# Starting the first self-attention unit from half of its row maxima: schedule, negated-max path and score waits

A Trainium2 kernel in raw Bass, reviewed for correctness before it was run.

## The reference

~~~python
import numpy as np
import jax
import jax.numpy as jnp
def _softmax(x, axis=-1):
    return jax.nn.softmax(x, axis=axis)
def _gelu(x):
    return jax.nn.gelu(x, approximate=True)
def _silu(x):
    return jax.nn.silu(x)
def _sigmoid(x):
    return jax.nn.sigmoid(x)
def _layernorm(x, axis=-1, eps=1e-05):
    m = jnp.mean(x, axis=axis, keepdims=True)
    v = jnp.var(x, axis=axis, keepdims=True)
    return (x - m) / jnp.sqrt(v + eps)
def _scatter_add(tgt, idx, src, axis=0):
    return tgt.at[idx].add(src)
def _segment_sum(src, seg, n):
    return jax.ops.segment_sum(src, seg, n)
kernel_name = 'mk_pixart_resid_d1_seqx_r4_b2ca75'
def setup_inputs(seed: int=0):
    np.random.seed(seed)
    _w = jnp.asarray
    def _rec_inputs():
        import jax
        import jax.numpy as jnp
        _rk = jax.random.key(seed)
        x = -0.0002928 + 1 * jax.random.normal(jax.random.fold_in(_rk, 1), (2, 1024, 256), jnp.float32)
        _lenS = 1024 - jax.random.randint(jax.random.fold_in(_rk, 7), (2,), 0, max(1, 1024 // 4) + 1, jnp.int32)
        _lenS2 = 77 - jax.random.randint(jax.random.fold_in(_rk, 8), (2,), 0, max(1, 77 // 4) + 1, jnp.int32)
        cond_1024 = 0.000887014 + 1.03683 * jax.random.normal(jax.random.fold_in(_rk, 11), (2, 256), jnp.float32)
        _ctx_1024P = jax.random.normal(jax.random.fold_in(_rk, 12), (2, 16, 256), jnp.float32)
        _ctx_1024c = jax.random.dirichlet(jax.random.fold_in(_rk, 512), 0.3 * jnp.ones((16,), jnp.float32), (2, 77))
        _ctx_1024t = jnp.einsum('bsk,bkd->bsd', _ctx_1024c, _ctx_1024P)
        _ctx_1024t = _ctx_1024t * jax.lax.rsqrt(jnp.mean(jnp.square(_ctx_1024t)) + 1e-12) * 0.953939
        ctx_1024 = -0.000761806 + 0.999296 * (_ctx_1024t + 0.3 * jax.random.normal(jax.random.fold_in(_rk, 612), (2, 77, 256), jnp.float32))
        return (x, cond_1024, ctx_1024)
    x, cond_1024, ctx_1024 = _rec_inputs()
    def _L0_xcond_setup():
        import jax, jax.numpy as jnp
        import numpy as np
        import math
        B, S, CTX, D, H, DH = (2, 512, 64, 256, 16, 64)
        INNER = H * DH
        DFF = 4 * D
        def layernorm(x, eps=1e-05):
            m = jnp.mean(x, axis=-1, keepdims=True)
            v = jnp.var(x, axis=-1, keepdims=True)
            return (x - m) * jax.lax.rsqrt(v + eps)
        def adaln(x, t, w, b):
            emb = t @ w + b
            scale, shift = jnp.split(emb, 2, axis=-1)
            return layernorm(x) * (1.0 + scale) + shift
        def mha(xq, ctx, wq, wk, wv, wo, bo):
            b, sq, _ = xq.shape
            sk = ctx.shape[1]
            q = (xq @ wq).reshape(b, sq, H, DH).transpose(0, 2, 1, 3)
            k = (ctx @ wk).reshape(b, sk, H, DH).transpose(0, 2, 1, 3)
            v = (ctx @ wv).reshape(b, sk, H, DH).transpose(0, 2, 1, 3)
            scores = jnp.einsum('bhqd,bhkd->bhqk', q, k) / math.sqrt(DH)
            attn = jax.nn.softmax(scores, axis=-1)
            out = jnp.einsum('bhqk,bhkd->bhqd', attn, v)
            out = out.transpose(0, 2, 1, 3).reshape(b, sq, INNER)
            return out @ wo + bo
        def glu_ff(x, w1, b1, w2, b2):
            u = x @ w1 + b1
            a, gate = jnp.split(u, 2, axis=-1)
            return a * jax.nn.gelu(gate, approximate=False) @ w2 + b2
        key = jax.random.key(seed)
        ks = jax.random.split(key, 24)
        s = 1.0 / math.sqrt(D)
        def n(k, shape, scale=1.0):
            return jax.random.normal(k, shape, dtype=jnp.float32) * scale
        return {'x': n(ks[0], (B, S, D)), 't': n(ks[1], (B, 1, D)), 'context': n(ks[2], (B, CTX, D)), 'attn1_wq': n(ks[3], (D, INNER), s), 'attn1_wk': n(ks[4], (D, INNER), s), 'attn1_wv': n(ks[5], (D, INNER), s), 'attn1_wo': n(ks[6], (INNER, D), s), 'attn1_bo': n(ks[7], (D,), 0.01), 'attn2_wq': n(ks[8], (D, INNER), s), 'attn2_wk': n(ks[9], (D, INNER), s), 'attn2_wv': n(ks[10], (D, INNER), s), 'attn2_wo': n(ks[11], (INNER, D), s), 'attn2_bo': n(ks[12], (D,), 0.01), 'ff_w1': n(ks[13], (D, 2 * DFF), s), 'ff_b1': n(ks[14], (2 * DFF,), 0.01), 'ff_w2': n(ks[15], (DFF, D), 1.0 / math.sqrt(DFF)), 'ff_b2': n(ks[16], (D,), 0.01), 'norm1_w': n(ks[17], (D, 2 * D), s), 'norm1_b': n(ks[18], (2 * D,), 0.01), 'norm2_w': n(ks[19], (D, 2 * D), s), 'norm2_b': n(ks[20], (2 * D,), 0.01), 'norm3_w': n(ks[21], (D, 2 * D), s), 'norm3_b': n(ks[22], (2 * D,), 0.01)}
    _L0_xcond_all = _L0_xcond_setup()
    _L0_xcond_in = {k: v for k, v in _L0_xcond_all.items() if k in ('attn1_wq', 'attn1_wk', 'attn1_wv', 'attn1_wo', 'attn1_bo', 'attn2_wq', 'attn2_wk', 'attn2_wv', 'attn2_wo', 'attn2_bo', 'ff_w1', 'ff_b1', 'ff_w2', 'ff_b2', 'norm1_w', 'norm1_b', 'norm2_w', 'norm2_b', 'norm3_w', 'norm3_b')}
    del _L0_xcond_all
    def _L0_ffn_setup():
        import jax, jax.numpy as jnp
        import numpy as np
        EPS = 1e-05
        def rmsnorm(x):
            return x * jax.lax.rsqrt(jnp.mean(x * x, axis=-1, keepdims=True) + EPS)
        def act_quant(x):
            scale = 127.0 / jnp.clip(jnp.max(jnp.abs(x), axis=-1, keepdims=True), 1e-05)
            q = jnp.clip(jnp.round(x * scale), -128.0, 127.0) / scale
            return x + jax.lax.stop_gradient(q - x)
        def weight_quant(w):
            scale = 1.0 / jnp.clip(jnp.mean(jnp.abs(w)), 1e-05)
            q = jnp.clip(jnp.round(w * scale), -1.0, 1.0) / scale
            return w + jax.lax.stop_gradient(q - w)
        def bitlinear(x, w, b):
            xq = act_quant(rmsnorm(x))
            wq = weight_quant(w)
            return jnp.einsum('bsd,fd->bsf', xq, wq) + b
        key = jax.random.key(seed)
        k0, k1, k2 = jax.random.split(key, 3)
        B, S, D, F = (2, 2048, 256, 1024)
        x = jax.random.normal(k0, (B, S, D), dtype=jnp.float32)
        w1 = jax.random.normal(k1, (F, D), dtype=jnp.float32) * (1.0 / np.sqrt(D))
        b1 = jnp.zeros((F,), dtype=jnp.float32)
        w2 = jax.random.normal(k2, (D, F), dtype=jnp.float32) * (1.0 / np.sqrt(F))
        b2 = jnp.zeros((D,), dtype=jnp.float32)
        return {'x': x, 'w1': w1, 'b1': b1, 'w2': w2, 'b2': b2}
    _L0_ffn_all = _L0_ffn_setup()
    _L0_ffn_in = {k: v for k, v in _L0_ffn_all.items() if k in ('w1', 'b1', 'w2', 'b2')}
    del _L0_ffn_all
    return {'x': x, 'cond_1024': cond_1024, 'ctx_1024': ctx_1024, 'L0_xcond_attn1_wq': _L0_xcond_in['attn1_wq'], 'L0_xcond_attn1_wk': _L0_xcond_in['attn1_wk'], 'L0_xcond_attn1_wv': _L0_xcond_in['attn1_wv'], 'L0_xcond_attn1_wo': _L0_xcond_in['attn1_wo'], 'L0_xcond_attn1_bo': _L0_xcond_in['attn1_bo'], 'L0_xcond_attn2_wq': _L0_xcond_in['attn2_wq'], 'L0_xcond_attn2_wk': _L0_xcond_in['attn2_wk'], 'L0_xcond_attn2_wv': _L0_xcond_in['attn2_wv'], 'L0_xcond_attn2_wo': _L0_xcond_in['attn2_wo'], 'L0_xcond_attn2_bo': _L0_xcond_in['attn2_bo'], 'L0_xcond_ff_w1': _L0_xcond_in['ff_w1'], 'L0_xcond_ff_b1': _L0_xcond_in['ff_b1'], 'L0_xcond_ff_w2': _L0_xcond_in['ff_w2'], 'L0_xcond_ff_b2': _L0_xcond_in['ff_b2'], 'L0_xcond_norm1_w': _L0_xcond_in['norm1_w'], 'L0_xcond_norm1_b': _L0_xcond_in['norm1_b'], 'L0_xcond_norm2_w': _L0_xcond_in['norm2_w'], 'L0_xcond_norm2_b': _L0_xcond_in['norm2_b'], 'L0_xcond_norm3_w': _L0_xcond_in['norm3_w'], 'L0_xcond_norm3_b': _L0_xcond_in['norm3_b'], 'L0_ffn_w1': _L0_ffn_in['w1'], 'L0_ffn_b1': _L0_ffn_in['b1'], 'L0_ffn_w2': _L0_ffn_in['w2'], 'L0_ffn_b2': _L0_ffn_in['b2']}
def reference(x, cond_1024, ctx_1024, L0_xcond_attn1_wq, L0_xcond_attn1_wk, L0_xcond_attn1_wv, L0_xcond_attn1_wo, L0_xcond_attn1_bo, L0_xcond_attn2_wq, L0_xcond_attn2_wk, L0_xcond_attn2_wv, L0_xcond_attn2_wo, L0_xcond_attn2_bo, L0_xcond_ff_w1, L0_xcond_ff_b1, L0_xcond_ff_w2, L0_xcond_ff_b2, L0_xcond_norm1_w, L0_xcond_norm1_b, L0_xcond_norm2_w, L0_xcond_norm2_b, L0_xcond_norm3_w, L0_xcond_norm3_b, L0_ffn_w1, L0_ffn_b1, L0_ffn_w2, L0_ffn_b2):
    import jax
    import jax.numpy as jnp
    def _L0_xcond_ref(x, t, context, attn1_wq, attn1_wk, attn1_wv, attn1_wo, attn1_bo, attn2_wq, attn2_wk, attn2_wv, attn2_wo, attn2_bo, ff_w1, ff_b1, ff_w2, ff_b2, norm1_w, norm1_b, norm2_w, norm2_b, norm3_w, norm3_b):
        import jax, jax.numpy as jnp
        import numpy as np
        import math
        B, S, CTX, D, H, DH = (2, 512, 64, 256, 16, 64)
        INNER = H * DH
        DFF = 4 * D
        def layernorm(x, eps=1e-05):
            m = jnp.mean(x, axis=-1, keepdims=True)
            v = jnp.var(x, axis=-1, keepdims=True)
            return (x - m) * jax.lax.rsqrt(v + eps)
        def adaln(x, t, w, b):
            emb = t @ w + b
            scale, shift = jnp.split(emb, 2, axis=-1)
            return layernorm(x) * (1.0 + scale) + shift
        def mha(xq, ctx, wq, wk, wv, wo, bo):
            b, sq, _ = xq.shape
            sk = ctx.shape[1]
            q = (xq @ wq).reshape(b, sq, H, DH).transpose(0, 2, 1, 3)
            k = (ctx @ wk).reshape(b, sk, H, DH).transpose(0, 2, 1, 3)
            v = (ctx @ wv).reshape(b, sk, H, DH).transpose(0, 2, 1, 3)
            scores = jnp.einsum('bhqd,bhkd->bhqk', q, k) / math.sqrt(DH)
            attn = jax.nn.softmax(scores, axis=-1)
            out = jnp.einsum('bhqk,bhkd->bhqd', attn, v)
            out = out.transpose(0, 2, 1, 3).reshape(b, sq, INNER)
            return out @ wo + bo
        def glu_ff(x, w1, b1, w2, b2):
            u = x @ w1 + b1
            a, gate = jnp.split(u, 2, axis=-1)
            return a * jax.nn.gelu(gate, approximate=False) @ w2 + b2
        h1 = adaln(x, t, norm1_w, norm1_b)
        x = mha(h1, h1, attn1_wq, attn1_wk, attn1_wv, attn1_wo, attn1_bo) + x
        h2 = adaln(x, t, norm2_w, norm2_b)
        x = mha(h2, context, attn2_wq, attn2_wk, attn2_wv, attn2_wo, attn2_bo) + x
        h3 = adaln(x, t, norm3_w, norm3_b)
        x = glu_ff(h3, ff_w1, ff_b1, ff_w2, ff_b2) + x
        return x
    def _L0_ffn_ref(x, w1, b1, w2, b2):
        import jax, jax.numpy as jnp
        import numpy as np
        EPS = 1e-05
        def rmsnorm(x):
            return x * jax.lax.rsqrt(jnp.mean(x * x, axis=-1, keepdims=True) + EPS)
        def act_quant(x):
            scale = 127.0 / jnp.clip(jnp.max(jnp.abs(x), axis=-1, keepdims=True), 1e-05)
            q = jnp.clip(jnp.round(x * scale), -128.0, 127.0) / scale
            return x + jax.lax.stop_gradient(q - x)
        def weight_quant(w):
            scale = 1.0 / jnp.clip(jnp.mean(jnp.abs(w)), 1e-05)
            q = jnp.clip(jnp.round(w * scale), -1.0, 1.0) / scale
            return w + jax.lax.stop_gradient(q - w)
        def bitlinear(x, w, b):
            xq = act_quant(rmsnorm(x))
            wq = weight_quant(w)
            return jnp.einsum('bsd,fd->bsf', xq, wq) + b
        h = bitlinear(x, w1, b1)
        h = jax.nn.gelu(h, approximate=False)
        return bitlinear(h, w2, b2)
    x = x + _L0_xcond_ref(_layernorm(x, axis=-1), cond_1024[:, None, :], ctx_1024, L0_xcond_attn1_wq, L0_xcond_attn1_wk, L0_xcond_attn1_wv, L0_xcond_attn1_wo, L0_xcond_attn1_bo, L0_xcond_attn2_wq, L0_xcond_attn2_wk, L0_xcond_attn2_wv, L0_xcond_attn2_wo, L0_xcond_attn2_bo, L0_xcond_ff_w1, L0_xcond_ff_b1, L0_xcond_ff_w2, L0_xcond_ff_b2, L0_xcond_norm1_w, L0_xcond_norm1_b, L0_xcond_norm2_w, L0_xcond_norm2_b, L0_xcond_norm3_w, L0_xcond_norm3_b)
    x = x + _L0_ffn_ref(_layernorm(x, axis=-1), L0_ffn_w1, L0_ffn_b1, L0_ffn_w2, L0_ffn_b2)
    return x
_drawn_inputs = setup_inputs
def setup_inputs(seed=0):
    import zlib
    import numpy as np
    out = dict(_drawn_inputs(seed))
    spreads = {'L0_ffn_b1': (0.0, 0.336), 'L0_ffn_b2': (0.0, 0.344)}
    factors = {'L0_xcond_attn1_bo': 8.0,
     'L0_xcond_attn2_bo': 8.0,
     'L0_xcond_ff_b1': 8.0,
     'L0_xcond_ff_b2': 22.551,
     'L0_xcond_norm1_b': 6.012,
     'L0_xcond_norm2_b': 23.505,
     'L0_xcond_norm3_b': 8.0}
    for name, (base, spread) in spreads.items():
        noise = np.random.default_rng([zlib.crc32(name.encode()), seed]).standard_normal(out[name].shape)
        drawn = base * np.exp(spread * noise) if base else spread * noise
        out[name] = jnp.asarray(drawn.astype(out[name].dtype))
    for name, factor in factors.items():
        out[name] = (out[name] * factor).astype(out[name].dtype)
    return out
~~~

## The kernel before

This version passed the check below.

Parts that the change does not touch are left out, as marked.

~~~python
from collections import namedtuple
from contextlib import ExitStack
import concourse.bass as bass
from concourse import mybir
ALU = mybir.AluOpType
ACT = mybir.ActivationFunctionType
AX_X = mybir.AxisListType.X
F32 = mybir.dt.float32
F16 = mybir.dt.float16
BF16 = mybir.dt.bfloat16
P = 128
B, S, D = 2, 1024, 256
CTX = 77
H, DH = 16, 64
INNER = H * DH
F = 1024
KC = D // P
TPB = S // P
NT = B * TPB
NP = H // 2
FC = F // P
HALF = 512
TPH = HALF // P
VW = 2 * DH + 1
VP = VW + 1
WS = 64.0
RING = 4
SUM_AT = 5
CREDIT = 2
UNITS = B * NP
CROSS_REST = (True, True, True, True)
CROSS_SPLITS = {(4, 0): 7, (14, 0): 8, (14, 2): 9}
LATE_OUT = True
EPS = 1e-5
SMALL = 10
MAGIC = 1.5 * 2.0 ** 23
FLOOR = 1e-5 * EPS ** 0.5
SCALE = DH ** -0.5
QS, QM, KH, KL = range(4)
Q_HI, Q_LO, K_HI, K_LO = range(4)
SELF_UNIT = (
# ... lines 42 to 61 left out
SELF_LAGS = {"POOL": {"proj": 5, "norm1": 2, "lo": 1},
             "ACT": {"scores": -1, "row": 1, "hi": 2, "q": -2},
             "DVE": {"rest": -3, "v": -1, "k": 2}}
SELF_RESTS = (14,)
CROSS_UNIT = (
# ... lines 67 to 72 left out
LAGS = {"DVE": {"q": 3, "max": 1, "v": 3, "rest": 2},
# ... lines 74 to 76 left out
class Attention:
# ... lines 78 to 105 left out
    def rests(self, g, c):
        mine = self.rest_on_pool(g, c)
        return mine, sum(self.rest_on_pool(v, i) == mine for v in range(g + 1) for i in range(self.chunks)
                         if (v, i) <= (g, c))
class Schedule:
    def __init__(self, AT):
        self.AT, self.steps, self.last = AT, [], {}
        self.turn, self.outer, self.items = 0, 0, [0, 0]
        self.outer_banks = (2,)
    def bank(self, inner):
        if inner:
            self.turn += 1
            return (self.turn - 1) % 2
        self.outer += 1
        return self.outer_banks[self.outer % len(self.outer_banks)]
    def add(self, kind, ai=0, g=0, what=None, c=None, bank=None):
        if kind == "item":
            self.items[ai] += 1
            bank = bank or self.bank(what[0] in ("max", "row"))
        elif kind in ("proj", "normT") and bank is None:
            bank = self.bank(kind == "normT" and len(self.outer_banks) > 1)
        step = Step(kind, ai, g, what, c, bank, self.last.get(bank), self.items[ai])
        if bank is not None:
            self.last[bank] = step
        self.steps.append(step)
        return step
    def proj(self, ai, b, half, t, bank=None):
        return self.add("proj", ai, 8 * b + 4 * half + 3, (b, half, t), None, bank)
    def norm(self, kind, n, bank=None):
        return self.add(kind, 0, n, bank=bank)
    def extras(self, ai, g, c):
        tile = 2 * (g % 4)
# ... lines 138 to 203 left out
    def unit(self, a, g, slots):
        ai = a.ai
        for c in range(a.chunks + 1):
# ... lines 207 to 214 left out
            for v, what in todo[:cut]:
                self.add("item", ai, v, what)
            if c >= 1:
                self.add("values", ai, g, c=c - 1)
            for k, (v, what) in enumerate(todo[cut:]):
                if c == a.chunks and a.kt == 1 and g + 1 < UNITS and k == len(todo) - cut - 1:
                    self.add("scores", ai, g + 1, c=0)
                self.add("item", ai, v, what)
            if c == a.chunks and a.kt == 1 and g + 1 < UNITS and not todo:
                self.add("scores", ai, g + 1, c=0)
            self.extras(ai, g, c)
    def attention(self):
        a, x = self.AT
        m = [[("max", h, t, kh) for t in range(2 * TPH) for kh in range(2)] for h in range(2)]
        slots = [[] for _ in range(a.chunks + 1)]
        def put(table, slot, du, *items):
            table[slot] += [(du, i) for i in items]
        k = 8
        for i, n in enumerate((2, 1, 2, 1, 2)):
            put(slots, i, 0, *m[1][k:k + n])
            k += n
        first = [[(0, i) for i in m[1][3 * c:3 * c + 3]] for c in range(5)] + [[(0, m[1][15])], [(0, ("row", 1))]]
        first += [[] for _ in range(a.chunks - 6)]
        put(slots, 5, 0, ("row", 1))
        own = [len(s) for s in slots]
        for i, what in enumerate([("q", 0), ("q", 1), ("k", 0), ("k", 1)]):
            put(slots, i, 1, what)
        k = 0
        for i, n in ((6, 2), (7, 2), (8, 3), (9, 2), (10, 3), (11, 2), (12, 2)):
            put(slots, i, 1, *m[0][k:k + n])
            k += n
        put(slots, 5, 1, ("v", 0))
        put(slots, 7, 1, ("v", 1))
        put(slots, 13, 1, m[1][0], ("row", 0), m[1][1])
        for i in (14, 15, 16):
            put(slots, i, 1, *m[1][2 * (i - 13):2 * (i - 12)])
        put(slots, 14, 0, ("out", 0))
        put(slots, 16, 0, ("out", 1))
        first = [f + s[n:] for f, s, n in zip(first, slots, own)]
        def first_item(kind, i, bank):
            self.add("item", 0, 0, (kind, i), bank=bank)
        for t in range(TPB + 2):
            if t < TPB:
# ... lines 258 to 263 left out
                self.add("setup", what="keys")
            if t == 6:
                first_item("q", 0, 2)
            if t == 7:
                first_item("k", 0, 4)
        first_item("q", 1, 2)
        first_item("k", 1, 4)
        self.add("setup", what="tokens")
        self.add("setup", what="embed")
        self.add("split", c=2)
        self.add("split_low", c=2)
        self.add("split", c=3)
        for what in m[0]:
            self.add("item", 0, 0, what)
        self.add("setup", what="rows")
        self.add("item", 0, 0, ("row", 0))
        first_item("v", 0, 2)
        first_item("v", 1, 4)
        self.add("setup", what="columns")
        self.add("scores", 0, 0, c=0)
        self.self_at = len(self.steps)
        n = [[("max", h, t, 0) for t in range(2)] for h in range(2)]
        self.boundary = {2: [(0, ("q", 0))], 3: [(0, ("q", 1))], 4: [(0, ("k", 0))], 6: [(1, ("q", 0))],
                         7: [(1, ("q", 1))], 8: [(1, ("k", 0))], 9: [(0, n[0][0])], 10: [(0, n[0][1]), (0, n[1][0])],
                         11: [(0, ("row", 0)), (0, n[1][1])], 12: [(0, ("row", 1)), (0, ("v", 0))]}
        for g in range(UNITS):
            if g in (0, UNITS - 1):
                self.unit(a, g, slots if g else first)
            else:
                self.self_unit(a, g)
        self.add("scores", 1, 0, c=0)
        self.cross_at = len(self.steps)
        self.outer_banks = (2, 3)
        for g in range(UNITS):
            self.cross_unit(x, g, n)
        for c in range(x.chunks):
            if not any(s.kind == "values" and (s.ai, s.g, s.c) == (1, UNITS - 1, c) for s in self.steps):
                self.add("values", 1, UNITS - 1, c=c)
# ... lines 302 to 331 left out
def build(nc, x, cond, ctx_in, w, out):
    AT = [Attention(0, "self", S), Attention(1, "cross", CTX)]
    schedule = Schedule(AT)
    STEPS = schedule.attention()
    PROGRAM = {engine: schedule.program(engine) for engine in ("PE", "ACT", "POOL", "DVE")}
    FF_STEPS = schedule.feed_forward()
    es = ExitStack()
    with es:
        def sb(name, shape, dt):
            return es.enter_context(nc.sbuf_tensor(name, shape, dt))
        def ps(name, shape, dt=F32):
            return es.enter_context(nc.psum_tensor(name, shape, dt))
        def sem(name):
            return es.enter_context(nc.semaphore(name))
        xr = sb("residual", [P, NT, D], F32)
        hT = sb("hT", [P, 2, KC, B * S], F16)
        W = sb("weights", [P, 4, 2, 2048], F16)
        OT = sb("attn_outT", [P, NP, 2, S], F16)
        HB = sb("head_operands", [P, 2, 2, 4, S], F16)
        ST = sb("qk_pairs", [P, 4, S], F16)
        VB = sb("values", [P, 2, TPB, 2, VP], F16)
        E = sb("exps", [P, RING, 1024], F32)
        R = sb("exps_rest", [P, RING, 1024], F16)
        stage = sb("stage", [P, 2, 2048], F32)
        Osb = sb("attn_out", [P, TPB, P], F32)
        rden = sb("rden", [P, 2, TPH], F32)
        STk = sb("ctx_keys", [P, 2, 2, 80], F16)
        mx = sb("maxes", [P, 2, TPB, 2], F32)
        nm = sb("neg_max", [P, 2, TPB], F32)
        nmT = sb("neg_max_rows", [TPB, 2, P], F16)
        bias = sb("bias_rows", [P, 4, D], F32)
        ctxT = sb("ctxT", [P, 2, KC, B, 80], F16)
        identf = sb("identf", [P, P], F32)
        identb = sb("identb", [P, P], BF16)
        ones = sb("ones", [P, P], F32)
        condT = sb("condT", [P, KC, B], F32)
        ncol = sb("norm_cols", [P, 3, 4, B], F32)
        fcol = sb("ff_b1_cols", [P, 16], F32)
        acol = sb("ff_b1_cols_ws", [P, FC], F32)
        xst = sb("x_stats", [P, 4, 6], F32)
        xmv = sb("x_mean_var", [P, NT, 2], F32)
        xrs = sb("x_rstd", [P, 2, NT], F32)
# ... lines 374 to 399 left out
        WU = W[:, 0:2, :, :].rearrange("p a h n -> p (a h n)").rearrange("p (h k n) -> p h k n", h=2, k=KC)
        WD = W[:, 2, :, :].rearrange("p h (f n) -> p h f n", f=FC)
# ... lines 402 to 407 left out
        QT = free_ot[:, 0:KC * B * S].bitcast(BF16).rearrange("p (k n) -> p k n", k=KC)
        U = free_ot[:, KC * B * S:KC * B * S + 2 * TPH * D].bitcast(F32).rearrange("p (t d) -> p t d", t=TPH)
# ... lines 410 to 414 left out
        SP_ = [ps(f"scores{i}", [P, 1024]) for i in range(2)]
        PV_ = [ps(f"outs{i}", [P, 512]) for i in range(2)]
        MM = ps("mixed", [P, 1024])
        M_ = [MM[:, i * 512:(i + 1) * 512] for i in range(2)]
        ITEM = [M_[0], M_[1], PV_[1][:, :], SP_[1][:, HALF:2 * HALF], PV_[0][:, :]]
# ... lines 420 to 443 left out
        u_done, ub = sem("u_done"), sem("ub")
        f_stat, f_var, f_step, f_ready = sem("f_stat"), sem("f_var"), sem("f_step"), sem("f_ready")
        class QSems:
            def __init__(s, n):
                s.amax, s.small, s.quant = sem(n + "_amax"), sem(n + "_small"), sem(n + "_quant")
                s.T, s.copied, s.mm = sem(n + "_T"), sem(n + "_copied"), sem(n + "_mm")
        q1, q2 = QSems("q1"), QSems("q2")
        q1_rr, q2_sq, q2_ms, q2_rr = sem("q1_rr"), sem("q2_sq"), sem("q2_ms"), sem("q2_rr")
        q1_step, q1_scale, q2_step, q2_scale = sem("q1_step"), sem("q1_scale"), sem("q2_step"), sem("q2_scale")
        gelu_quant_odd = sem("gelu_quant_odd")
        h_lin, h_gelu, out_ready = sem("h_lin"), sem("h_gelu"), sem("out_ready")
        finished = [sem(f"finished{i}") for i in range(2)]
        class Sems:
            def __init__(s, n):
                s.item = sem(n + "_item")
                s.scores = sem(n + "_scores")
                s.exps = sem(n + "_exps")
                s.rest_v, s.rest_p = sem(n + "_rest_v"), sem(n + "_rest_p")
                s.exp_slots = sem(n + "_exp_slots")
                s.recip = sem(n + "_recip")
                s.summed = sem(n + "_summed")
                s.qk_hi, s.qk = sem(n + "_qk_hi"), sem(n + "_qk")
                s.v_hi, s.v = sem(n + "_v_hi"), sem(n + "_v")
                s.o_hi, s.o = sem(n + "_o_hi"), sem(n + "_o")
                s.heads = [sem(f"{n}_head{i}") for i in range(2)]
                s.maxed, s.negmax = sem(n + "_maxed"), sem(n + "_negmax")
                s.row = sem(n + "_row")
                s.rows = [sem(f"{n}_rows{i}") for i in range(2)]
        for a in AT:
            a.sem = Sems(a.name)
        VE, RS, VR, VN, VNE, RR, NM, NB, AM, C4, DQ, RC, M6, C7 = range(14)
        SS, MS, RR2, AM2, C42, DQ2, RC2, M62, C72 = range(9)
        NCH = B * S // HALF
        FRONT = [(g * TPH, TPH) for g in range(NCH - 1)] + [(NT - TPH, 2), (NT - 2, 2)]
        def hidden(i):
            return SP_[i % 2][:, :] if i in (0, 2, 3, 5, 6, 7, 8, 10, 11, 12, 13, 14, 15) else MM[:, :]
        def front_of(i):
            return [t <= i < t + n for t, n in FRONT].index(True)
        def hbuf(i, n=1):
            src = stage4 if i < NT - TPH else E
            return src[:, i % RING, :] if n == 1 else src[:, i % RING:i % RING + n, :]
        block = es.enter_context(nc.Block())
        def project_no(ai, b, half, t):
            return ((2 * ai + b) * 2 + half) * TPB + t
        def consumed(st):
            if st.kind == "proj":
                return x_new, project_no(st.ai, *st.what) + 1
            if st.kind == "normT":
                return hT_full, 2 * (st.g + 1)
            a, s, kind, i = AT[st.ai], AT[st.ai].sem, st.what[0], st.what[1]
            if kind in ("q", "k"):
                return s.qk, a.qk_no(st.g, st.what) + 1
            if kind == "v":
                return s.v, a.v_items * st.g + i + 1
            if kind == "max":
                return s.maxed, 2 * a.max_items * st.g + a.max_no(st.what) + 1
            if kind == "row":
                return s.row, CREDIT + 2 * st.g + i + 1
            return s.o, CREDIT + 2 * st.g + i + 1
        def split_parts(n, part):
            if n < 4:
                return W[:, n, part, :], raw[:, n, :], w_loaded[n], 16
            if n < 8:
                return W[:, n - 4, part, :], stage[:, n % 2, :], stage_loaded[n % 2], 16 if n < 6 else 32
            if n < 10:
                return WU[:, part, n - 8, :], stage[:, n - 8, :], stage_loaded[n - 8], 48
            return W[:, 2, part, :], stage[:, 0, :], stage_loaded[0], 64
        def queries(a, g, which):
            r = which + (0 if a.kt > 1 else 2 * (g % 2))
            return ST[:, r, :]
        def keys(a, g, which):
            return ST[:, 2 + which, :] if a.kt > 1 else STk[:, g % 2, which, :]
        PASSES = ((0, 0), (0, 1), (1, 0))
        def at_least(eng, semaphore, n):
            if not (isinstance(n, int) and n <= 0):
                eng.wait_ge(semaphore, n)
        @block.sync
        def _(sp):
            def load(dst, name, rows, semaphore):
                sp.dma_start(dst.rearrange("p (k n) -> p k n", k=rows),
                             w[name].rearrange("(k p) n -> p k n", p=P)).then_inc(semaphore, 16)
            def load_x(i):
# ... lines 526 to 542 left out
            def restack(ai, g):
                a, s, par = AT[ai], AT[ai].sem, g % 2
                sp.wait_ge(s.qk, a.qk_items * (g + 1))
                if ai == 1 and g < 2:
                    sp.wait_ge(AT[0].sem.scores, AT[0].chunks * (UNITS - 1 + g))
                if ai == 1 and g >= 2:
                    sp.wait_ge(s.scores, a.chunks * (g - 1))
                for h in range(2):
                    if ai == 1:
# ... lines 552 to 592 left out
            s = AT[1].sem
            sp.wait_ge(s.scores, AT[1].chunks * (UNITS - 1))
            sp.wait_ge(s.rows[1], 16 * UNITS + CREDIT)
            sp.dma_start(xs, x.rearrange("b (t p) d -> p (b t) d", p=P)).then_inc(x_again, 16)
            sp.wait_ge(s.o, CREDIT + 2 * UNITS)
# ... lines 598 to 606 left out
        def _(pe):
# ... lines 608 to 628 left out
            def setup(what):
# ... lines 630 to 633 left out
                elif what == "columns":
                    pe.wait_ge(emb_rows, 4)
                    columns(1, SP_[1])
                    columns(2, SP_[1])
                    tr(SP_[1][:, 32:48], fbr[:, :], identf[0:16, 0:16]).then_inc(emb_T, 1)
                    for b in range(B):
                        for k in range(KC):
                            o = HALF + (b * KC + k) * CTX
                            last = tr(SP_[1][:, o:o + CTX], cst[:, b, k * P:(k + 1) * P], identf[0:CTX, 0:CTX])
                    last.then_inc(ctx_T, 1)
            def norm_T(n, bank):
                pe.wait_ge(nrm_done, n + 1)
                for k in range(KC):
                    last = tr(ITEM[bank][:, k * P:(k + 1) * P], nrm[:, n % 2, k * P:(k + 1) * P], identf[:, :])
                last.then_inc(hT_T, 1)
            def project(ai, b, half, t, g, bank):
                s = AT[ai].sem
                if t % TPH < 2:
                    pe.wait_ge(s.o, CREDIT + 2 * g + t // TPH + 1)
                if t == 0:
                    pe.wait_ge(split_done, 4 + 4 * ai)
# ... lines 655 to 661 left out
            def item(ai, g, what, m):
# ... lines 663 to 665 left out
                if kind in ("q", "k"):
                    if (ai, g) == (0, 0):
                        pe.wait_ge(hT_done, TPH * (what[1] + 1))
                        pe.wait_ge(split_done, 1 if kind == "q" else 2)
                    elif what == ("q", 0) and hp == 0:
# ... lines 671 to 691 left out
                elif kind == "max":
                    _, h, t, kh = what
                    hb = HB[:, par, h, :, :]
                    if (t, kh) == (0, 0):
                        pe.wait_ge(s.heads[h], 16 * a.restack_dmas * (g + 1) + CREDIT)
                        if (ai, g) == (0, 0):
                            pe.wait_ge(cleared, 16)
                    if ai == 0:
                        last = mm(m[:, :], hb[:, QS, t * P:(t + 1) * P], hb[:, KH, kh * HALF:(kh + 1) * HALF],
                                  start=True, stop=True)
                    else:
                        for i in range(TPH):
                            q = t * TPH + i
                            last = mm(m[:, i * CTX:(i + 1) * CTX], hb[:, QS, q * P:(q + 1) * P], hb[:, KH, 0:CTX],
                                      start=True, stop=True)
                elif kind == "row":
                    pe.wait_ge(s.negmax, CREDIT + 2 * g + what[1] + 1)
                    last = tr(m[0:TPB, 0:P], nm[:, what[1], :], identf[:, :])
                else:
                    pe.wait_ge(s.summed, CREDIT + 4 * g + 3 + what[1])
                    for i in range(TPH):
                        last = tr(m[:, i * P:(i + 1) * P], Osb[:, what[1] * TPH + i, :], identf[:, :])
                last.then_inc(s.item, 1)
            def scores(ai, g, c):
                a, s, par = AT[ai], AT[ai].sem, g % 2
                h, half, gr = a.chunk(c)
                before = a.chunks * g + c - 1
                if ai == 1 and before < 1:
                    pe.wait_ge(AT[0].sem.exps, CREDIT + AT[0].chunks * UNITS + before)
                elif before > 0:
                    pe.wait_ge(s.exps, CREDIT + before)
                elif before == 0:
                    pe.wait_ge(cols_ready, 4)
                    pe.wait_ge(ctx_ready, 2)
                else:
                    pe.wait_ge(emb_rows, 4)
                if ai == 1 and c % 2 == 0:
                    pe.wait_ge(s.summed, CREDIT + 4 * g + c - 2 if g or c else CREDIT)
                if c % (2 * a.groups) == 0:
                    pe.wait_ge(s.rows[h], 16 * (g + 1) + CREDIT)
                hb = HB[:, par, h, :, half * HALF:(half + 1) * HALF]
                for j in range(a.kpc):
                    k0 = (gr * a.kpc + j) * P
                    kb = HB[:, par, h, :, k0:k0 + a.ks]
                    o = SP_[c % 2][0:a.ks, j * HALF:(j + 1) * HALF]
                    mm(o, kb[:, KH, :], hb[:, QS, :], start=True, stop=False)
                    last = mm(o, kb[:, KL, :], hb[:, QM, :], start=False, stop=True)
                last.then_inc(s.scores, 1)
            def values(ai, g, c):
                a, s, par = AT[ai], AT[ai].sem, g % 2
                h, half, gr = a.chunk(c)
# ... lines 743 to 780 left out
            pe.wait_ge(*consumed(schedule.last[3]))
            pe.wait_ge(AT[1].sem.exps, CREDIT + AT[1].chunks * UNITS)
            pe.wait_ge(AT[1].sem.summed, CREDIT + 4 * UNITS)
            pe.wait_ge(hT_done, 2 * NT + TPB)
            pe.wait_ge(split_done, 10)
            def up(tc, f, *free):
                for bank_free in free:
                    pe.wait_ge(*bank_free)
                if f == 0 and tc > 1:
                    pe.wait_ge(hT_done, 2 * NT + (tc + 1) * TPH)
                for half in range(2):
                    for n_, (wh, xh) in enumerate(PASSES):
# ... lines 793 to 808 left out
            MB = [m.bitcast(BF16) for m in M_]
            def front_T(g, *free):
                t0, n = FRONT[g]
                for bank_free in free:
                    pe.wait_ge(*bank_free)
                pe.wait_ge(q1.quant, t0 + n)
                for k in range(KC):
                    for t in range(n):
                        last = tr(M_[k][:, t * P:(t + 1) * P], U[:, t0 % TPH + t, k * P:(k + 1) * P], identf[:, :])
                    last.then_inc(q1.T, 1)
            def means():
                pe.wait_ge(hT_full, 2 * 3 * NT)
                pe.wait_ge(abs_sum, 2)
                for i in range(2):
                    mm(M_[0][:, i:i + 1], ones[:, :], aw[:, i, 0:1], start=True, stop=True).then_inc(sum_all, 1)
            def tern_T(i, *free):
                for bank_free in free:
# ... lines 826 to 963 left out
        def _(act):
            A = nc.scalar.activation
# ... lines 966 to 968 left out
            act.wait_ge(zeroed, 1)
            A(warmed[:, :], epsc[:, :], ACT.Copy).then_inc(warm, 1)
            def split_hi_part(n):
                dst, src, loaded, count = split_parts(n, 0)
                act.wait_ge(loaded, count)
                A(dst, src, ACT.Copy, scale=WS).then_inc(split_hi, 1)
            def setup(what):
                if what == "columns":
                    act.wait_ge(ctx_T, 1)
                    A(ctxT[:, 0, :, :, 0:CTX], SP_[1][:, HALF:HALF + B * KC * CTX].rearrange("p (b k n) -> p k b n", b=B, k=KC),
                      ACT.Copy).then_inc(ctx_hi, 1)
            def scaled(n):
                act.wait_ge(split_hi, n + 1)
                A(raw[:, n, :], raw[:, n, :], ACT.Copy, scale=WS).then_inc(w_scaled, 1)
            split_hi_part(0)
            split_hi_part(1)
            def first_norm(n):
                act.wait_ge(ln1_done, n + 1)
                act.wait_ge(x_rs2, n // 4 + 1)
                if n >= 2:
                    act.wait_ge(hT_T, n - 1)
                A(nrm[:, n % 2, :], xr[:, n, :], ACT.Copy, scale=xrs[:, 1, n:n + 1]).then_inc(nrm_done, 1)
            def h_hi(n):
                t = n % NT
                act.wait_ge(hT_full, 2 * n + 2)
                A(hT[:, 0, :, t * P:(t + 1) * P], hf[:, n % 2, :, :], ACT.Copy).then_inc(hT_hi, 1)
            def item(ai, g, what, m, n_item):
                a, s, kind, par = AT[ai], AT[ai].sem, what[0], g % 2
                if kind == "max":
                    return
                act.wait_ge(s.item, n_item)
                if kind in ("q", "k"):
                    n = g if ai == 0 else g - 1
                    for h in range(2):
                        if ai == 1 and g < 2:
                            act.wait_ge(AT[0].sem.heads[h], 16 * AT[0].restack_dmas * UNITS + CREDIT)
                        elif n > 0:
                            act.wait_ge(s.heads[h], 16 * a.restack_dmas * n + CREDIT)
                    wid = HALF if kind == "q" or ai == 0 else CTX
                    dst = (queries if kind == "q" else keys)(a, g, 0)
                    A(dst[:, what[1] * HALF:what[1] * HALF + wid], m[:, 0:wid],
                      ACT.Copy, scale=1 / WS).then_inc(s.qk_hi, 1)
                elif kind == "v":
                    n = a.v_tiles
                    A(VB[0:a.ks, par, what[1] * n:(what[1] + 1) * n, :, DH:2 * DH],
                      m[0:a.ks, 0:n * P].rearrange("p (t h d) -> p t h d", h=2, d=DH),
                      ACT.Copy, scale=1 / WS).then_inc(s.v_hi, 1)
                elif kind == "row":
                    if ai == 1 and g == 0:
                        act.wait_ge(AT[0].sem.rows[what[1]], 16 * UNITS + CREDIT)
                    act.wait_ge(s.rows[what[1]], 16 * g + CREDIT)
                    A(nmT[:, what[1], :], m[0:TPB, 0:P], ACT.Copy).then_inc(s.row, 1)
                    act.wait_ge(s.row, CREDIT + 2 * g + what[1] + 1)
                    act.dma_start(HB[DH:DH + 1, par, what[1], QM, :].rearrange("a (t q) -> a t q", t=TPB),
                                  nmT[:, what[1], :]).then_inc(s.rows[what[1]], 16)
                else:
                    batch, hp = 2 * ai + g // NP, g % NP
                    if batch and hp % 4 == 0:
                        act.wait_ge(proj_done, (2 * (batch - 1) + hp // 4 + 1) * TPB)
                    A(OT[:, hp, 0, what[1] * HALF:(what[1] + 1) * HALF], m[:, :], ACT.Copy).then_inc(s.o_hi, 1)
            def exps(ai, g, c):
                a, s = AT[ai], AT[ai].sem
                act.wait_ge(s.scores, a.chunks * g + c + 1)
                if ai == 1 and g == 0:
                    act.wait_ge(AT[0].sem.exp_slots, AT[0].chunks * UNITS + c + 1)
                else:
                    act.wait_ge(s.exp_slots, a.chunks * g + c + 1)
                n = a.kpc * HALF
                A(E[0:a.ks, c % RING, 0:n], SP_[c % 2][0:a.ks, 0:n], ACT.Exp, scale=SCALE).then_inc(s.exps, 1)
            def piece(st):
                if st.kind == "item":
                    item(st.ai, st.g, st.what, ITEM[st.bank], st.no)
                elif st.kind == "scores":
                    exps(st.ai, st.g, st.c)
# ... lines 1043 to 1052 left out
            for a in AT:
                act.sem_inc(a.sem.exp_slots, RING)
                for semaphore in [a.sem.row, a.sem.exps] + a.sem.rows:
                    act.sem_inc(semaphore, CREDIT)
            for st in PROGRAM["ACT"]:
# ... lines 1058 to 1074 left out
            def tern_copy(i):
                for k in range(KC):
# ... lines 1077 to 1080 left out
                    if i == 0:
                        A(w1T[:, k, :], src, ACT.Copy).then_inc(w_copied, 1)
                    else:
                        A(w2T[:, :, k * P:(k + 1) * P], src.rearrange("p (f n) -> p f n", f=FC), ACT.Copy).then_inc(w_copied, 1)
            def gelu(i):
                act.wait_ge(h_lin, i + 1)
# ... lines 1087 to 1106 left out
            def hi(tc, f):
                if f == 0 and tc:
                    act.wait_ge(down_done, tc * TPH)
                elif f == 0:
                    act.wait_ge(proj_done, 7 * TPB)
                act.wait_ge(z_full, tc * FC + f + 1)
                A(zT[:, f, 0, :], E[:, 2 + f % 2, 0:HALF], ACT.Copy, scale=1 / WS).then_inc(z_hi, 1)
            def steps(tc, f):
                for st in FF_STEPS.get((tc, f), ()):
# ... lines 1116 to 1244 left out
        def _(pool):
            G = nc.gpsimd
# ... lines 1247 to 1251 left out
            G.memset(minus[:, :], -1.0).then_inc(zeroed, 1)
            G.memset(identf[:, :], 0.0).then_inc(cleared, 1)
            G.memset(identb[:, :], 0.0).then_inc(cleared, 1)
            pool.wait_ge(cleared, 2)
# ... lines 1256 to 1259 left out
            for par in range(2):
                for h in range(2):
                    for part in (QM, KL):
                        G.memset(HB[DH:P, par, h, part, :].bitcast(F32), 0.0).then_inc(cleared, 1)
            def ones_rows():
                pool.wait_ge(cleared, 10)
                for par in range(2):
                    for h in range(2):
                        G.memset(HB[DH:DH + 1, par, h, KL, :], 1.0).then_inc(cleared, 1)
                pool.wait_ge(cleared, 14)
                for par in range(2):
                    G.memset(VB[:, par, :, :, 2 * DH:VW], 1.0).then_inc(cleared, 1)
            def rstd(n, par, ready):
                pool.wait_ge(ready, n + 1)
# ... lines 1274 to 1322 left out
            def rest(ai, g, c):
                a, s = AT[ai], AT[ai].sem
                if a.rest_on_pool(g, c):
                    pool.wait_ge(s.exps, CREDIT + a.chunks * g + c + 1)
                    e, n = E[0:a.ks, c % RING, 0:a.kpc * HALF], a.kpc * HALF
                    G.tensor_tensor(R[0:a.ks, c % RING, 0:n], e,
# ... lines 1329 to 1359 left out
            def front(g):
                t0, n = FRONT[g]
                c = slice(t0, t0 + n)
                ec, mh, mi = (x[:, :].to_broadcast([P, n]) for x in (epsc, mhalf, minus))
                pool.wait_ge(f_var, t0 + n)
                G.tensor_tensor(fc[:, VE, c], fmv[:, c, 1], ec, ALU.add).then_inc(f_step, 1)
                G.tensor_tensor(fc[:, NM, c], fmv[:, c, 0], mi, ALU.mult).then_inc(f_step, 1)
# ... lines 1367 to 1455 left out
        def _(dve):
            V = nc.vector
# ... lines 1458 to 1541 left out
            def item(ai, g, what, m, n_item):
# ... lines 1543 to 1550 left out
                elif kind == "v":
                    dve.wait_ge(s.v_hi, a.v_items * g + what[1] + 1)
                    n = a.v_tiles
                    src = m[0:a.ks, 0:n * P].rearrange("p (t d) -> p t d", d=DH)
                    vb = VB[0:a.ks, par, what[1] * n:(what[1] + 1) * n, :, :].rearrange("p t h c -> p (t h) c")
                    V.scalar_tensor_tensor(out=vb[:, :, 0:DH], in0=src, scalar=1 / WS, in1=vb[:, :, DH:2 * DH],
                                           op0=ALU.mult, op1=ALU.subtract).then_inc(s.v, 1)
                elif kind == "max":
                    _, h, t, kh = what
                    if (t, kh) == (0, 0):
                        dve.wait_ge(s.negmax, CREDIT + 2 * g + h - 1)
                    dve.wait_ge(s.item, n_item)
                    if ai == 0:
                        V.tensor_reduce(mx[:, h, t, kh:kh + 1], m[:, :], AX_X, ALU.max).then_inc(s.maxed, 1)
                    else:
                        V.tensor_reduce(mx[:, h, t * TPH:(t + 1) * TPH, 0],
                                        m[:, 0:TPH * CTX].rearrange("p (t n) -> p t n", n=CTX), AX_X,
                                        ALU.max).then_inc(s.maxed, 1)
                    if a.max_no(what) % a.max_items == a.max_items - 1:
                        if ai == 1 and g == 0:
                            dve.wait_ge(AT[0].sem.row, CREDIT + 2 * UNITS)
                        dve.wait_ge(s.row, CREDIT + 2 * g + h - 1)
                        dve.wait_ge(s.maxed, 2 * a.max_items * g + a.max_no(what) + 1)
                        V.tensor_reduce(nm[:, h, :], mx[:, h, :, 0:a.max_parts], AX_X, ALU.max,
                                        negate=True).then_inc(s.negmax, 1)
                elif kind == "out":
                    dve.wait_ge(s.o_hi, 2 * g + what[1] + 1)
                    ot = OT[:, g % NP, :, what[1] * HALF:(what[1] + 1) * HALF]
                    V.tensor_tensor(ot[:, 1, :], m[:, :], ot[:, 0, :], ALU.subtract).then_inc(s.o, 1)
            def rest(ai, g, c):
                a, s = AT[ai], AT[ai].sem
                if not a.rest_on_pool(g, c):
                    dve.wait_ge(s.exps, CREDIT + a.chunks * g + c + 1)
                    e, n = E[0:a.ks, c % RING, 0:a.kpc * HALF], a.kpc * HALF
                    V.tensor_tensor(R[0:a.ks, c % RING, 0:n], e,
                                    e.bitcast(BF16).rearrange("p (n two) -> p n two", two=2)[:, :, 1],
                                    ALU.subtract).then_inc(s.rest_v, 1)
            def sums(ai, g, c):
                a, s = AT[ai], AT[ai].sem
                h, half, gr = a.chunk(c)
                if gr != a.groups - 1:
                    return
                dve.wait_ge(s.exp_slots, RING + a.chunks * g + c + 1)
                o = outs(a, c)[:, 0:TPH * (DH + 1)].rearrange("p (t c) -> p t c", c=DH + 1)
                V.reciprocal(rden[:, half, :], o[:, :, DH]).then_inc(s.recip, 1)
                dve.wait_ge(s.recip, 4 * g + 2 * h + half + 1)
                V.tensor_tensor(Osb[:, half * TPH:(half + 1) * TPH, h * DH:(h + 1) * DH], o[:, :, 0:DH],
                                rden[:, half, :].unsqueeze(2).to_broadcast([P, TPH, DH]),
                                ALU.mult).then_inc(s.summed, 1)
# ... lines 1600 to 1645 left out
            def abs_sums(i):
                dve.wait_ge(stage_loaded[1 - i], 64 if i == 0 else 80)
                V.tensor_reduce(aw[:, i, 0:1], stage[:, 1 - i, :], AX_X, ALU.add,
                                apply_absolute_value=True).then_inc(abs_sum, 1)
            def mean_abs():
                dve.wait_ge(sum_all, 2)
# ... lines 1652 to 1674 left out
            def front_quantise(g):
                t0, n = FRONT[g]
                c = slice(t0, t0 + n)
                u = U[:, t0 % TPH:t0 % TPH + n, :]
                dve.wait_ge(u_done, t0 + n)
                V.tensor_reduce(fc[:, AM, c], u, AX_X, ALU.max, apply_absolute_value=True).then_inc(q1.amax, 1)
                dve.wait_ge(q1.amax, g + 1)
                V.tensor_scalar(fc[:, RC, c], fc[:, AM, c], FLOOR, 1.0 / 127.0, ALU.max, ALU.mult).then_inc(q1.small, 1)
# ... lines 1683 to 1698 left out
            def gelu_max(j):
                c = slice(2 * j, 2 * j + 2)
                dve.wait_ge(h_gelu, 2 * j + 2)
                V.tensor_reduce(gc[:, AM2, c], hbuf(2 * j, 2), AX_X, ALU.max, apply_absolute_value=True).then_inc(q2.amax, 1)
            def gelu_columns(j):
                c = slice(2 * j, 2 * j + 2)
# ... lines 1705 to 1873 left out
_X = "L0_xcond_"
_WEIGHTS = [_X + n for n in ("attn1_wq", "attn1_wk", "attn1_wv", "attn1_wo", "attn1_bo", "attn2_wq", "attn2_wk",
# ... lines 1876 to 1878 left out
def kernel(**inputs):
# ... lines 1880 to 1885 left out
    for name in ["x", "cond_1024", "ctx_1024"] + _WEIGHTS:
        a = _np.ascontiguousarray(inputs[name])
        arrays[f"in_{name}_dram"] = a
        args[name] = nc.dram_tensor(f"in_{name}_dram", a.shape, _mybir.dt.from_np(a.dtype), kind="ExternalInput").ap()
    out = nc.dram_tensor("out_0_dram", (B, S, D), _mybir.dt.float32, kind="ExternalOutput").ap()
# ... lines 1891 to 1895 left out
~~~

## The change

The scores of unit 0, head 0 need only the negated maxima of query tiles 0 to 3 while they work on the first half of the queries. The change reduces, transposes and loads those four tiles early, through a new item kind "first" with its own semaphores and its own slot of `nmT`. The last four maxima of head 0 and its shortened "row" item move among the first score chunks. Chunk 0 then waits only for the early half-row, and chunk 4, the first of the second query half, waits for the rest.

~~~diff
--- before.py
+++ after.py
@@ -120,9 +120,9 @@
         return self.outer_banks[self.outer % len(self.outer_banks)]
     def add(self, kind, ai=0, g=0, what=None, c=None, bank=None):
         if kind == "item":
             self.items[ai] += 1
-            bank = bank or self.bank(what[0] in ("max", "row"))
+            bank = bank or self.bank(what[0] in ("max", "row", "first"))
         elif kind in ("proj", "normT") and bank is None:
             bank = self.bank(kind == "normT" and len(self.outer_banks) > 1)
         step = Step(kind, ai, g, what, c, bank, self.last.get(bank), self.items[ai])
         if bank is not None:
@@ -232,10 +232,13 @@
         k = 8
         for i, n in enumerate((2, 1, 2, 1, 2)):
             put(slots, i, 0, *m[1][k:k + n])
             k += n
-        first = [[(0, i) for i in m[1][3 * c:3 * c + 3]] for c in range(5)] + [[(0, m[1][15])], [(0, ("row", 1))]]
-        first += [[] for _ in range(a.chunks - 6)]
+        line = m[0][12:] + [("row", 0)] + m[1] + [("row", 1)]
+        first, k = [], 0
+        for n in (3, 4, 3, 3, 3, 3, 3) + (0,) * (a.chunks - 6):
+            first.append([(0, i) for i in line[k:k + n]])
+            k += n
         put(slots, 5, 0, ("row", 1))
         own = [len(s) for s in slots]
         for i, what in enumerate([("q", 0), ("q", 1), ("k", 0), ("k", 1)]):
             put(slots, i, 1, what)
@@ -272,14 +275,18 @@
         self.add("setup", what="embed")
         self.add("split", c=2)
         self.add("split_low", c=2)
         self.add("split", c=3)
-        for what in m[0]:
+        for what in m[0][:8]:
             self.add("item", 0, 0, what)
         self.add("setup", what="rows")
-        self.add("item", 0, 0, ("row", 0))
+        self.add("item", 0, 0, ("first", 0))
         first_item("v", 0, 2)
+        for what in m[0][8:10]:
+            self.add("item", 0, 0, what)
         first_item("v", 1, 4)
+        for what in m[0][10:12]:
+            self.add("item", 0, 0, what)
         self.add("setup", what="columns")
         self.add("scores", 0, 0, c=0)
         self.self_at = len(self.steps)
         n = [[("max", h, t, 0) for t in range(2)] for h in range(2)]
@@ -357,9 +364,9 @@
         rden = sb("rden", [P, 2, TPH], F32)
         STk = sb("ctx_keys", [P, 2, 2, 80], F16)
         mx = sb("maxes", [P, 2, TPB, 2], F32)
         nm = sb("neg_max", [P, 2, TPB], F32)
-        nmT = sb("neg_max_rows", [TPB, 2, P], F16)
+        nmT = sb("neg_max_rows", [TPB, 3, P], F16)
         bias = sb("bias_rows", [P, 4, D], F32)
         ctxT = sb("ctxT", [P, 2, KC, B, 80], F16)
         identf = sb("identf", [P, P], F32)
         identb = sb("identb", [P, P], BF16)
@@ -452,8 +459,9 @@
         q1_step, q1_scale, q2_step, q2_scale = sem("q1_step"), sem("q1_scale"), sem("q2_step"), sem("q2_scale")
         gelu_quant_odd = sem("gelu_quant_odd")
         h_lin, h_gelu, out_ready = sem("h_lin"), sem("h_gelu"), sem("out_ready")
         finished = [sem(f"finished{i}") for i in range(2)]
+        first_negmax, first_row, first_loaded = sem("first_negmax"), sem("first_row"), sem("first_loaded")
         class Sems:
             def __init__(s, n):
                 s.item = sem(n + "_item")
                 s.scores = sem(n + "_scores")
@@ -496,8 +504,10 @@
             if kind == "v":
                 return s.v, a.v_items * st.g + i + 1
             if kind == "max":
                 return s.maxed, 2 * a.max_items * st.g + a.max_no(st.what) + 1
+            if kind == "first":
+                return first_row, 1
             if kind == "row":
                 return s.row, CREDIT + 2 * st.g + i + 1
             return s.o, CREDIT + 2 * st.g + i + 1
         def split_parts(n, part):
@@ -507,8 +517,10 @@
                 return W[:, n - 4, part, :], stage[:, n % 2, :], stage_loaded[n % 2], 16 if n < 6 else 32
             if n < 10:
                 return WU[:, part, n - 8, :], stage[:, n - 8, :], stage_loaded[n - 8], 48
             return W[:, 2, part, :], stage[:, 0, :], stage_loaded[0], 64
+        def first_tile(ai, g, what):
+            return TPH if (ai, g, what) == (0, 0, ("row", 0)) else 0
         def queries(a, g, which):
             r = which + (0 if a.kt > 1 else 2 * (g % 2))
             return ST[:, r, :]
         def keys(a, g, which):
@@ -705,9 +717,13 @@
                             last = mm(m[:, i * CTX:(i + 1) * CTX], hb[:, QS, q * P:(q + 1) * P], hb[:, KH, 0:CTX],
                                       start=True, stop=True)
                 elif kind == "row":
                     pe.wait_ge(s.negmax, CREDIT + 2 * g + what[1] + 1)
-                    last = tr(m[0:TPB, 0:P], nm[:, what[1], :], identf[:, :])
+                    t0 = first_tile(ai, g, what)
+                    last = tr(m[0:TPB - t0, 0:P], nm[:, what[1], t0:TPB], identf[:, :])
+                elif kind == "first":
+                    pe.wait_ge(first_negmax, 1)
+                    last = tr(m[0:TPH, 0:P], nm[:, 0, 0:TPH], identf[:, :])
                 else:
                     pe.wait_ge(s.summed, CREDIT + 4 * g + 3 + what[1])
                     for i in range(TPH):
                         last = tr(m[:, i * P:(i + 1) * P], Osb[:, what[1] * TPH + i, :], identf[:, :])
@@ -726,9 +742,11 @@
                 else:
                     pe.wait_ge(emb_rows, 4)
                 if ai == 1 and c % 2 == 0:
                     pe.wait_ge(s.summed, CREDIT + 4 * g + c - 2 if g or c else CREDIT)
-                if c % (2 * a.groups) == 0:
+                if (ai, g, c) == (0, 0, 0):
+                    pe.wait_ge(first_loaded, 16)
+                elif c % (2 * a.groups) == 0 or (ai, g, c) == (0, 0, a.groups):
                     pe.wait_ge(s.rows[h], 16 * (g + 1) + CREDIT)
                 hb = HB[:, par, h, :, half * HALF:(half + 1) * HALF]
                 for j in range(a.kpc):
                     k0 = (gr * a.kpc + j) * P
@@ -1016,12 +1034,18 @@
                 elif kind == "row":
                     if ai == 1 and g == 0:
                         act.wait_ge(AT[0].sem.rows[what[1]], 16 * UNITS + CREDIT)
                     act.wait_ge(s.rows[what[1]], 16 * g + CREDIT)
-                    A(nmT[:, what[1], :], m[0:TPB, 0:P], ACT.Copy).then_inc(s.row, 1)
+                    t0 = first_tile(ai, g, what)
+                    A(nmT[0:TPB - t0, what[1], :], m[0:TPB - t0, 0:P], ACT.Copy).then_inc(s.row, 1)
                     act.wait_ge(s.row, CREDIT + 2 * g + what[1] + 1)
-                    act.dma_start(HB[DH:DH + 1, par, what[1], QM, :].rearrange("a (t q) -> a t q", t=TPB),
-                                  nmT[:, what[1], :]).then_inc(s.rows[what[1]], 16)
+                    act.dma_start(HB[DH:DH + 1, par, what[1], QM, t0 * P:S].rearrange("a (t q) -> a t q", t=TPB - t0),
+                                  nmT[0:TPB - t0, what[1], :]).then_inc(s.rows[what[1]], 16)
+                elif kind == "first":
+                    A(nmT[0:TPH, 2, :], m[0:TPH, 0:P], ACT.Copy).then_inc(first_row, 1)
+                    act.wait_ge(first_row, 1)
+                    act.dma_start(HB[DH:DH + 1, 0, 0, QM, 0:HALF].rearrange("a (t q) -> a t q", t=TPH),
+                                  nmT[0:TPH, 2, :]).then_inc(first_loaded, 16)
                 else:
                     batch, hp = 2 * ai + g // NP, g % NP
                     if batch and hp % 4 == 0:
                         act.wait_ge(proj_done, (2 * (batch - 1) + hp // 4 + 1) * TPB)
@@ -1570,10 +1594,14 @@
                         if ai == 1 and g == 0:
                             dve.wait_ge(AT[0].sem.row, CREDIT + 2 * UNITS)
                         dve.wait_ge(s.row, CREDIT + 2 * g + h - 1)
                         dve.wait_ge(s.maxed, 2 * a.max_items * g + a.max_no(what) + 1)
-                        V.tensor_reduce(nm[:, h, :], mx[:, h, :, 0:a.max_parts], AX_X, ALU.max,
+                        t0 = first_tile(ai, g, ("row", h))
+                        V.tensor_reduce(nm[:, h, t0:TPB], mx[:, h, t0:TPB, 0:a.max_parts], AX_X, ALU.max,
                                         negate=True).then_inc(s.negmax, 1)
+                    if (ai, g, what) == (0, 0, ("max", 0, TPH - 1, 1)):
+                        dve.wait_ge(s.maxed, 2 * TPH)
+                        V.tensor_reduce(nm[:, 0, 0:TPH], mx[:, 0, 0:TPH, :], AX_X, ALU.max, negate=True).then_inc(first_negmax, 1)
                 elif kind == "out":
                     dve.wait_ge(s.o_hi, 2 * g + what[1] + 1)
                     ot = OT[:, g % NP, :, what[1] * HALF:(what[1] + 1) * HALF]
                     V.tensor_tensor(ot[:, 1, :], m[:, :], ot[:, 0, :], ALU.subtract).then_inc(s.o, 1)
~~~

## The check

The check is the build for the chip, then a run in the instruction-level simulator with its race detector on. The run must end, and the outputs must be finite and agree with the reference within bounds. The ways it can end:

A. it passes
B. a data race: two accesses to the same memory (SBUF, PSUM or DRAM) that nothing orders, a PSUM bank conflict among them
C. a semaphore race: a wait that different increments can meet, or an increment or clear that is not ordered with a wait and can change what the wait sees
D. deadlock or hang: instructions wait on each other for ever, whether the build finds the cycle, the simulator stops, or the run times out
E. NaN or inf turns up in an output or on the way
F. wrong values: finite, but they differ from the reference by more than the check allows
G. a read of memory that was never written or still holds another tile's data, or an access out of bounds
H. the build refuses the kernel: no space, an operand or instruction that the hardware rules do not allow, or a check of the builder such as low-precision accumulation
I. the chip stops the program with an error

## The review, before the run

**Schedule.** `line` holds 4 + 1 + 16 + 1 = 22 items. The counts 3+4+3+3+3+3+3 make 22, and with `(0,) * (a.chunks - 6)` there are 17 slots, matching `range(a.chunks + 1)`. Head 0 items 0–7, 8–9 and 10–11 are issued before the loop and 12–15 inside it, each once. `max_no` still rises, so the `s.maxed` counts in `consumed` remain true.

**Early reduction.** Item `("max", 0, 3, 1)` is the eighth, and `dve.wait_ge(s.maxed, 2 * TPH)` waits for 8. It writes `nm[:, 0, 0:4]`. The later reduction has `t0 = 4` and writes the other four columns after `s.maxed` reaches 16. `s.negmax` still rises once per head: the row waits for CREDIT+1 = 3, which is met by that second reduction.

**Reuse of `mx` and `nm`.** Unit 1 rewrites `mx` after `negmax` 3, and its items also wait on `s.item` counts beyond "first", which PE issues only after `first_negmax`. Its `nm` write waits for `s.row` 3, behind both transposes. Closed.

**PSUM banks.** "first" counts as inner, so banks alternate: max 7 in bank 1, first in 0, max 8 in 1, max 9 in 0. Max 9 waits on the new `return first_row, 1`. Row 0 falls in bank 1 behind max 14, and head 1 item 1 waits for `s.row` 3. ACT, DVE and PE never share a bank unordered.

**Half rows.** The "first" DMA writes `HB[DH:DH+1, 0, 0, QM, 0:HALF]`. Row 0 writes `t0 * P:S`, which is 512 to 1023. Chunks 0–3 read only columns 0–511, so the second DMA may run beside them. `(0,0,0)` waits for `first_loaded` 16. Chunk 4 waits for `rows[0]` = 16 + CREDIT, and chunk 8 still waits for `rows[1]`. The clearing memsets precede both DMAs through the `cleared` 16 wait on the first max item. Unit 2's write to the same row follows `first_loaded` through PE and `s.item`.

**`nmT`.** Slot 2 is written once and read by one DMA after `act.wait_ge(first_row, 1)`. Slot 0 keeps its `s.rows` wait. Source and destination are 4×128 on both short DMAs.

**Deadlock.** PE reaches "first" after max 7, and DVE and ACT need nothing later to serve it. Slot 1 deserves the least trust: max 15, row 0, head 1 items 0 and 1, then the next unit's `("q", 1)`. Item 1 shares row 0's bank, so ACT must do row 0 before `q` 1 and before the exps of chunk 3.

With lags counted in steps (the ordering code is not shown), row 0 at r moves to r+1. `q` at r+3 moves to r+1, or r+2 if the values step lies between. Chunk 3's scores step then stands at r+5, since the values step lies somewhere in slot 1; its exps moves to r+4. The tie is safe if original order breaks it, as a stable sort does.

In slot 6, row 1 is followed by two max items before chunk 8, the same margin as before. Head 1 item 15 now comes directly before row 1, which costs a stall but no cycle.

**Unhandled kind.** PE, ACT and `consumed` have a "first" branch. DVE's visible branches ignore it, as they ignore "row".

**Space.** `nmT` grows by 256 bytes per partition. The visible buffers sum to about 201,000 bytes before the change, against roughly 213,000 usable according to the Trainium skill's "SBUF — State Buffer". The hidden allocations leave that margin unknown. Three more semaphores look harmless.

**Numerics.** Each query keeps the same maximum, the same fp16 rounding and the same exponent shift. Tiles 0–3 are exactly query half 0. The `QM` row was cleared, so no unwritten bytes are read.

Chances: A 0.87, B 0.03, C 0.01, D 0.04, E 0.005, F 0.015, G 0.005, H 0.02, I 0.005.

Forecast: A

## The result

The version passed the check. It also gave the right result on a Trainium2 chip.

## Which parts matter

Each of these was run through the same check:

- the change without its part at lines 709 to 730 (from `last = tr(m[0:TPB, 0:P], nm[:, what[1], :], identf[:, :])`) of the kernel before: deadlocked ("DeadlockException: Deadlock detected! / simulate(): machine quiescent with 38 timeline(s) still parked — deadlock: /   core 0 I-15608: parked on SemWait { wait: SyncWait { sync_type: semaphore, id: 201, ant_name: Some("self_item"), wait_mode: sem_ge_imm, wait_value: Some(13), wait_reg: None }, receive_overhead_ns: 8 }")
- the change without its part at lines 1020 to 1576 (from `A(nmT[:, what[1], :], m[0:TPB, 0:P], ACT.Copy).then_inc(s.row, 1)`) of the kernel before: deadlocked ("DeadlockException: Deadlock detected! / simulate(): machine quiescent with 35 timeline(s) still parked — deadlock: /   core 0 I-15606: parked on SemWait { wait: SyncWait { sync_type: semaphore, id: 201, ant_name: Some("self_item"), wait_mode: sem_ge_imm, wait_value: Some(13), wait_reg: None }, receive_overhead_ns: 8 }")

## Why

**The new item needs all its engines.** By the printed code, `q` 0, `k` 0, `q` 1 and `k` 1 are self items 1–4, head 0 maxima 0–7 are 5–12, and "first" is 13. Both reduced runs stopped with a timeline parked on `self_item` at 13. That is the wait `act.wait_ge(s.item, n_item)` makes for "first".

- Without the part at 709–730, PE has no "first" branch. Item 13 falls into the "out" branch, whose wait is CREDIT + 3 = 5 on `s.summed`, so three sums of unit 0. Those follow values steps that PE issues after "first". PE would wait on its own later work, and ACT on PE.
- Without the part at 1020–1576, DVE never increments `first_negmax`. PE issues max 7, then stands at `pe.wait_ge(first_negmax, 1)`, which no instruction can meet. ACT waits for PE's item.

The reports print only one parked wait, so the PE side is read from the code.

In the full change the chain closes. DVE reduces after `dve.wait_ge(s.maxed, 2 * TPH)`, which is 8 and needs only maxima 0–7. PE then transposes, ACT copies and issues the DMA, and max 9, which takes bank 0 after "first", is held by `return first_row, 1`. None of these waits on anything placed after "first".

**The half rows.** The early DMA fills columns `0:HALF`, the later one `t0 * P:S`, which is 512 to 1023. Chunks 0–3 cover query half 0; chunk 0 waits for `first_loaded` 16 and chunks 1–3 follow it on PE. Chunk 4 is the first to read the other half and gets its wait from `(ai, g, c) == (0, 0, a.groups)`. Without that clause nothing printed orders chunk 4's read of the `QM` row behind the second DMA: a race, with cleared or partly loaded maxima. That slip was not run.

**The counts.** The early path has its own `first_negmax`, `first_row` and `first_loaded`. So `s.negmax`, `s.row` and `s.rows[0]` still rise by 1, 1 and 16 for head 0 of unit 0, and every later formula in `g` holds. Incrementing `s.row` for "first", for instance, would have met the later waits one item early (not run).

**Storage.** For head 0 of unit 0, where `t0` is 4, `nm[:, 0, 0:TPH]` and `nm[:, h, t0:TPB]` are disjoint columns. Slot 2 of `nmT` keeps the early DMA's source clear of the later copy into slot 0. Had slot 0 been reused, the wait on `s.rows[0]` would not have covered the early DMA; the order would have rested on PE, which in step order waits for `first_loaded` at chunk 0 before it transposes row 0 (not run).

**Numerics.** Each query gets the same maximum through the same fp16 copy; only the time changes.

**Not settled.** No run took out only the chunk 4 wait, the third `nmT` slot, the `consumed` branch or the inner bank choice. The per-engine reordering of slot 1 lies in lines left out, so its safety rests on the pass, not on a count. The early part of each reduced run hides whatever would fail later: the old chunk 0 wait restored in the first of them was never reached.

## On a chip

The chip run gave the right result, so little is left open for this version beyond run-to-run timing: one good run does not sample every timing of the two DMAs. They use separate semaphores, `first_loaded` and `s.rows[0]`, so the warning in the Trainium skill's "DMA: Bandwidth & Descriptors" that two DMAs in flight on one semaphore can fill a count early does not touch them. In step order the second is also issued after the first has landed, since PE waits for `first_loaded` at chunk 0 before row 0's transpose. No timing on the chip is shown, so whether the earlier start saves time is open.

## The review in hindsight

The forecast of A was right. The step that decided it was "PE reaches "first" after max 7, and DVE and ACT need nothing later to serve it", together with the half-row paragraph matching chunks 0–3 to columns 0–511 and chunk 4 to `rows[0]`. The two reduced runs show that the new parts are needed: remove PE's part, or the ACT and DVE parts, and the program stops at item 13. That nothing later is needed is borne out by the pass.

The place given the least trust, slot 1, was worked through under a stated assumption about lags and ties. The pass agrees with the conclusion but does not confirm that arithmetic. The sentence "ACT, DVE and PE never share a bank unordered" is wider than its proof, which follows the banks of a few items; the line where PE applies the `consumed` wait to an item is not printed.

## What to carry to other kernels

When a new kind of work item is added to a program spread over several engines, check that each engine that must act on it has its own branch, and see what its `else` would do with it. Here, leaving out PE's part, or the ACT and DVE parts together, ended in a deadlock at that item. When a transfer is split so that a consumer can start early, give the early half its own semaphore and place a wait before the first consumer of the late half. Keep the old semaphores' totals unchanged, so that formulas in the trip number stay true.
